# A change to a kernel

A Trainium2 kernel in Tile for eight cores. Each change is traced through the code before it is run; then its result is given, and at the end why.

## The inputs

From the reference program:

~~~python
kernel_name = 'mk_seq_preln_d1_jaxref_r8_008e20'
~~~

The reference program's inputs, by name, type and shape, before any split over the cores:

~~~text
L0_attn_x: bfloat16 [32, 256, 128]
L0_attn_W_in: bfloat16 [512, 128]
L0_attn_conv_w: bfloat16 [256, 1, 4]
L0_attn_conv_b: bfloat16 [256]
L0_attn_W_gate: bfloat16 [96, 256]
L0_attn_W_delta: bfloat16 [256, 64]
L0_attn_delta_bias: bfloat16 [256]
L0_attn_A_log: bfloat16 [256, 16]
L0_attn_D: bfloat16 [256]
L0_attn_W_out: bfloat16 [128, 256]
L0_ffn_gate_w: bfloat16 [8, 128]
L0_ffn_w_gate: bfloat16 [8, 128, 176]
L0_ffn_w_up: bfloat16 [8, 128, 176]
L0_ffn_w_down: bfloat16 [8, 176, 128]
L0_ffn_sw_gate: bfloat16 [128, 352]
L0_ffn_sw_up: bfloat16 [128, 352]
L0_ffn_sw_down: bfloat16 [352, 128]
~~~

## The kernel

This version passes the check below. Lines that stand in the diff are not repeated here, as marked.

~~~python
import numpy as np
import ml_dtypes
import concourse.bass as bass
from concourse import mybir
from concourse.kernels.custom_comms.mesh import tile_mesh_allgather_device
ALU = mybir.AluOpType
AF = mybir.ActivationFunctionType
BF = mybir.dt.bfloat16
F32 = mybir.dt.float32
AX = mybir.AxisListType.X
CORES = ("core_a", "core_b", "hbm")
GROUPS = [list(range(8))]
H2 = 2
NG = 2
S = 16
E = 8
FE = 176
NF = E * FE
NSH = 352
def input_shard_spec():
    return {"L0_attn_x": (CORES, None, None)}
def kernel(tc, ins, outs):
    nc = tc.nc
    out = outs[0][:, :, :]
    V, G, A, PE, SP = nc.vector, nc.gpsimd, nc.scalar, nc.tensor, nc.sync
    I = {k[3:]: v[(slice(None),) * len(v.shape)] for k, v in ins.items()}
    x_d = I["attn_x"]
    cst = np.zeros((128, 192), np.float32)
    cst[:, :128] = np.eye(128)
    cst[:, 128:] = np.tile(np.eye(64), (2, 1))
    cst_d = nc.inline_tensor(cst.astype(ml_dtypes.bfloat16), name="cst")
# ... lines 32 to 38 stand in the diff
        tc.tile_pool(name="psy", bufs=2, space=bass.MemoryType.PSUM) as py,
# ... lines 40 to 52 stand in the diff
        win = wp.tile([128, 4, 128], BF, name="win")
        A.dma_start(out=win[:], in_=I["attn_W_in"].rearrange("(a p) d -> p a d", p=128))
        cw = wp.tile([128, 2, 4], BF, name="cw")
        A.dma_start(out=cw[:], in_=I["attn_conv_w"].rearrange("(a p) o k -> p a (o k)", p=128))
        wg_ = wp.tile([96, 256], BF, name="wgate")
        SP.dma_start(out=wg_[:], in_=I["attn_W_gate"])
        wd_ = wp.tile([128, 2, 64], BF, name="wdelta")
        SP.dma_start(out=wd_[:], in_=I["attn_W_delta"].rearrange("(a p) r -> p a r", p=128))
        rows = wp.tile([1, 2, 256], BF, name="rows")
        SP.dma_start(out=rows[:, 0, :], in_=I["attn_conv_b"].unsqueeze(0))
        SP.dma_start(out=rows[:, 1, :], in_=I["attn_delta_bias"].unsqueeze(0))
        alog = wp.tile([128, 2, S], BF, name="alog")
# ... lines 65 to 135 stand in the diff
            e0 = (128 * j) // FE
            e1 = (128 * j + 127) // FE
            if e0 == e1:
                segs.append([(e0, None)])
            else:
# ... lines 141 to 201 stand in the diff
                    PE.matmul(pz[:], wz[:, a, m * 128:(m + 1) * 128], u[g][:, a], start=(a == 0), stop=False)
# ... lines 203 to 354 stand in the diff
~~~

## The check

Each version is built for the chip and then run in the instruction-level simulator with its race detector on. The run must end, and the outputs must be finite and agree with the reference within bounds. A version can fail by a data race, a semaphore race, a deadlock, NaN or inf, wrong values, a read of memory that it has not written, or a refusal by the build. The simulator fills memory that was never written with NaN and refuses most reads of bytes that still belong to an earlier tile. Tile gives a tile its slot at its first write; tiles of one tag take their slots in the order in which the code first writes them, while other ready work may be reordered; a deadlock over slots is found when the kernel is built. The race detector takes semaphore waits and drains, with what follows from them, as order. Queue order serves between TensorE's matmuls and transposes, except in the row-tile case below; on another engine it does not order a compute instruction's write after an earlier compute instruction's read, whatever the distance. It also counts as data races, when nothing orders them, two engines on one PSUM bank and 32-partition quadrant, reads included; two matmuls from different row tiles of one tiling mode into one bank and quadrant; and two Pool instructions in which different Q7 cores both read or both write the same 16 partitions, the cores being counted from each operand's start partition. A wait on an engine's compute instruction covers its earlier compute instructions. Most reads of SBUF or PSUM bytes last written under another tensor's name are refused, padding included.

## Change 1, to the kernel above

~~~diff
--- before.py
+++ after.py
@@ -32,7 +32,7 @@
     with (
         tc.tile_pool(name="w", bufs=1) as wp,
         tc.tile_pool(name="act", bufs=1) as ap,
-        tc.tile_pool(name="rot", bufs=4) as rp,
+        tc.tile_pool(name="rot", bufs=2) as rp,
         tc.tile_pool(name="dr", bufs=1, space=bass.MemoryType.DRAM) as dp,
         tc.tile_pool(name="psx", bufs=2, space=bass.MemoryType.PSUM) as px,
         tc.tile_pool(name="psm", bufs=4, space=bass.MemoryType.PSUM) as pm,
@@ -40,13 +40,12 @@
     ):
         def mm_bank(name, dt=F32, cols=512):
             return pm.tile([128, cols], dt, name=name, tag="mm")
-        xt = []
-        for g in range(NG):
-            t = wp.tile([128, 4, 128], BF, name=f"x{g}")
+        xt = [wp.tile([128, 4, 128], BF, name=f"x{g}") for g in range(NG)]
+        def load_x(g):
             for q in range(2):
-                SP.dma_start(out=t[64 * q:64 * q + 64],
-                             in_=x_d[2 * g + q].rearrange("(b p) d -> p b d", p=64))
-            xt.append(t)
+                SP.dma_start(out=xt[g][64 * q:64 * q + 64].rearrange("p b d -> p (b d)"),
+                             in_=x_d[2 * g + q].rearrange("(t b) d -> t (b d)", b=4))
+        load_x(0)
         cs = wp.tile([128, 192], BF, name="cs")
         A.dma_start(out=cs[:], in_=cst_d[:, :])
         ident = cs[:, :128]
@@ -65,71 +64,101 @@
         A.dma_start(out=alog[:], in_=I["attn_A_log"].rearrange("(a p) s -> p a s", p=128))
         dsk = wp.tile([128, 2], BF, name="dsk")
         A.dma_start(out=dsk[:], in_=I["attn_D"].rearrange("(a p) -> p a", p=128))
+        load_x(1)
         wo_ = wp.tile([128, 256], BF, name="wout")
         SP.dma_start(out=wo_[:], in_=I["attn_W_out"])
         gw_ = wp.tile([8, 128], BF, name="gw")
         SP.dma_start(out=gw_[:], in_=I["ffn_gate_w"])
-        wg = wp.tile([128, NF + NSH], BF, name="wg")
+        xr = []
+        for n in range(4):
+            t = wp.tile([128, 2, 128], BF, name=f"xr{n}")
+            SP.dma_start(out=t[:].rearrange("p c d -> p (c d)"), in_=x_d[n].rearrange("(t c) d -> t (c d)", c=2))
+            xr.append(t)
+        wg = wp.tile([128, 14 * 128], BF, name="wg")
+        wu = wp.tile([128, 14 * 128], BF, name="wu")
+        wdn = wp.tile([128, 14, 128], BF, name="wdn")
+        G.memset(wg[:, NF + NSH:], 0.0)
+        G.memset(wu[:, NF + NSH:], 0.0)
+        G.memset(wdn[96:, 13, :], 0.0)
         SP.dma_start(out=wg[:, :NF].rearrange("d (e f) -> d e f", e=E),
                      in_=I["ffn_w_gate"].rearrange("e d f -> d e f"))
-        SP.dma_start(out=wg[:, NF:], in_=I["ffn_sw_gate"])
-        wu = wp.tile([128, NF + NSH], BF, name="wu")
+        SP.dma_start(out=wg[:, NF:NF + NSH], in_=I["ffn_sw_gate"])
         SP.dma_start(out=wu[:, :NF].rearrange("d (e f) -> d e f", e=E),
                      in_=I["ffn_w_up"].rearrange("e d f -> d e f"))
-        SP.dma_start(out=wu[:, NF:], in_=I["ffn_sw_up"])
-        wdn = wp.tile([128, 14, 128], BF, name="wdn")
+        SP.dma_start(out=wu[:, NF:NF + NSH], in_=I["ffn_sw_up"])
         SP.dma_start(out=wdn[:, :11, :], in_=I["ffn_w_down"].rearrange("e f d -> (e f) d")
                      .rearrange("(j p) d -> p j d", p=128))
         SP.dma_start(out=wdn[:, 11:13, :], in_=I["ffn_sw_down"][:256].rearrange("(j p) d -> p j d", p=128))
         SP.dma_start(out=wdn[:96, 13, :], in_=I["ffn_sw_down"][256:])
+        xnT = [ap.tile([128, 2, 259], BF, name=f"xnT{g}") for g in range(NG)]
+        u = [ap.tile([128, 2, 512], BF, name=f"u{g}") for g in range(NG)]
+        so = [ap.tile([128, 2, 2, 256], BF, name=f"so{g}") for g in range(NG)]
+        dl = [ap.tile([128, 2, 512], BF, name=f"dl{g}") for g in range(NG)]
+        du = [ap.tile([128, 2, 512], BF, name=f"du{g}") for g in range(NG)]
+        duT = [ap.tile([128, 4, 2, 128], BF, name=f"duT{g}") for g in range(NG)]
+        dgb = [ap.tile([128, 4, S, 64], BF, name=f"dgb{g}") for g in range(NG)]
+        cbc = [ap.tile([128, 2, S, 256], BF, name=f"cbc{g}") for g in range(NG)]
+        yg = [ap.tile([128, 2, 256], BF, name=f"yg{n}") for n in range(4)]
+        for g in range(NG):
+            G.memset(xnT[g][:, :, 0:3], 0.0)
         ones = wp.tile([1, 512], BF, name="ones")
         V.memset(ones[:], 1.0)
         npow = wp.tile([128, 4], F32, name="npow")
         V.memset(npow[:], -0.5)
-        cwf = wp.tile([128, 2, 4], F32, name="cwf")
-        V.tensor_copy(out=cwf[:], in_=cw[:])
+        def nat(ap_):
+            return ap_.rearrange("p (b q t) -> p q b t", b=4, q=2)
+        def tim(ap_):
+            return ap_.rearrange("p q (t b) -> p q b t", b=4)
+        def ln_stats(src, nb):
+            st = rp.tile([128, nb, 6], F32, name="st")
+            mv = rp.tile([128, nb, 2], F32, name="mv")
+            for b in range(nb):
+                V.bn_stats(out=st[:, b, :], in_=src[:, b, :])
+            for b in range(nb):
+                V.bn_aggr(out=mv[:, b, :], in_=st[:, b, :])
+            ve = rp.tile([128, nb], F32, name="ve")
+            V.tensor_scalar(out=ve[:], in0=mv[:, :, 1], scalar1=1e-5, scalar2=None, op0=ALU.add)
+            rs = rp.tile([128, nb], F32, name="rs")
+            G.tensor_tensor(out=rs[:], in0=ve[:], in1=npow[:, :nb], op=ALU.pow)
+            return mv, rs
         wint = wp.tile([128, 4, 256], BF, name="wint")
-        for a in range(2):
-            ps = mm_bank("ps_wint")
-            dg = rp.tile([128, 4, 128], BF, name="dgk", bufs=2)
-            for k in range(4):
-                V.tensor_scalar(out=dg[:, k, :], in0=ident, scalar1=cwf[:, a, k:k + 1], scalar2=None, op0=ALU.mult)
-            PE.matmul(ps[:], win[:, a, :], dg[:].rearrange("p k h -> p (k h)"), start=True, stop=True)
-            A.copy(wint[:, :, a * 128:(a + 1) * 128], ps[:].rearrange("p (k h) -> p k h", k=4))
         wot = wp.tile([128, 2, 128], BF, name="wot")
-        pt = mm_bank("pt1", BF, 1024)
-        for a in range(2):
-            PE.transpose(pt[:, a * 128:(a + 1) * 128], win[:, 2 + a, :], ident)
-        for a in range(2):
-            PE.transpose(pt[:, 256 + a * 96:256 + a * 96 + 96], wg_[:, a * 128:(a + 1) * 128], ident[:96, :96])
-        for a in range(2):
-            PE.transpose(pt[:, 512 + a * 128:512 + (a + 1) * 128], wo_[:, a * 128:(a + 1) * 128], ident)
-        PE.transpose(pt[:, 768:776], gw_[:], ident[:8, :8])
-        A.copy(wot[:], pt[:, :256].rearrange("p (a h) -> p a h", a=2))
         wbc = wp.tile([128, 2, 32], BF, name="wbc")
-        A.copy(wbc[:], pt[:, 256:448].rearrange("p (a h) -> p a h", a=2)[:, :, 64:96])
+        wz = wp.tile([128, 2, 256], BF, name="wz")
+        nega = wp.tile([128, 2, S], F32, name="nega")
+        ddiag = wp.tile([128, 2, 128], BF, name="ddiag")
+        def prep_in():
+            cwf = wp.tile([128, 2, 4], F32, name="cwf")
+            V.tensor_copy(out=cwf[:], in_=cw[:])
+            for a in range(2):
+                ps = mm_bank("ps_wint")
+                dg = rp.tile([128, 4, 128], BF, name="dgk")
+                for k in range(4):
+                    V.tensor_scalar(out=dg[:, k, :], in0=ident, scalar1=cwf[:, a, k:k + 1], scalar2=None, op0=ALU.mult)
+                PE.matmul(ps[:], win[:, a, :], dg[:].rearrange("p k h -> p (k h)"), start=True, stop=True)
+                A.copy(wint[:, :, a * 128:(a + 1) * 128], ps[:].rearrange("p (k h) -> p k h", k=4))
+        def prep_gate():
+            pt2 = mm_bank("pt2", BF, 1024)
+            for a in range(2):
+                PE.transpose(pt2[:64, a * 128:(a + 1) * 128], wd_[:, a, :], ident)
+            for a in range(2):
+                PE.transpose(pt2[:, 256 + a * 96:256 + a * 96 + 96], wg_[:, a * 128:(a + 1) * 128], ident[:96, :96])
+            for a in range(2):
+                PE.transpose(pt2[:, 512 + a * 128:512 + (a + 1) * 128], win[:, 2 + a, :], ident)
+            wdt = wp.tile([64, 256], BF, name="wdt")
+            V.tensor_copy(out=wdt[:], in_=pt2[:64, :256])
+            V.tensor_copy(out=wbc[:], in_=pt2[:, 256:448].rearrange("p (a h) -> p a h", a=2)[:, :, 64:96])
+            V.tensor_copy(out=wot[:], in_=pt2[:, 512:768].rearrange("p (a h) -> p a h", a=2))
+            psd = mm_bank("psd")
+            for a in range(2):
+                PE.matmul(psd[:, a * 256:(a + 1) * 256], wg_[:64, a * 128:(a + 1) * 128], wdt[:], start=True, stop=True)
+            A.copy(wz[:], psd[:].rearrange("p (a h) -> p a h", a=2))
+            A.activation(nega[:], alog[:], AF.Exp)
+            V.tensor_scalar(out=nega[:], in0=nega[:], scalar1=-1.0, scalar2=None, op0=ALU.mult)
         wout = wp.tile([128, 2, 128], BF, name="woutT")
-        V.tensor_copy(out=wout[:], in_=pt[:, 512:768].rearrange("p (a h) -> p a h", a=2))
-        gwt = wp.tile([128, 8], BF, name="gwt")
-        V.tensor_copy(out=gwt[:], in_=pt[:, 768:776])
-        pt2 = mm_bank("pt2", BF, 1024)
-        for a in range(2):
-            PE.transpose(pt2[:64, a * 128:(a + 1) * 128], wd_[:, a, :], ident)
-        wdt = wp.tile([64, 256], BF, name="wdt")
-        V.tensor_copy(out=wdt[:], in_=pt2[:64, :256])
-        psd = mm_bank("psd")
-        for a in range(2):
-            PE.matmul(psd[:, a * 256:(a + 1) * 256], wg_[:64, a * 128:(a + 1) * 128], wdt[:], start=True, stop=True)
-        wz = wp.tile([128, 2, 256], BF, name="wz")
-        A.copy(wz[:], psd[:].rearrange("p (a h) -> p a h", a=2))
-        dskf = wp.tile([128, 2], F32, name="dskf")
-        V.tensor_copy(out=dskf[:], in_=dsk[:])
-        ddiag = wp.tile([128, 2, 128], BF, name="ddiag")
-        for a in range(2):
-            V.tensor_scalar(out=ddiag[:, a, :], in0=ident, scalar1=dskf[:, a:a + 1], scalar2=None, op0=ALU.mult)
-        nega = wp.tile([128, 2, S], F32, name="nega")
-        A.activation(nega[:], alog[:], AF.Exp)
-        V.tensor_scalar(out=nega[:], in0=nega[:], scalar1=-1.0, scalar2=None, op0=ALU.mult)
+        gwc = wp.tile([128, 2, 8], BF, name="gwc")
+        wog = wp.tile([128, 2, 2, 8], BF, name="wog")
+        xrT = wp.tile([128, 4, 2, 128], BF, name="xrT")
         segs = []
         nsplit = 0
         for j in range(11):
@@ -141,61 +170,80 @@
                 segs.append([(e0, nsplit), (e1, nsplit + 1)])
                 nsplit += 2
         wuz = wp.tile([128, nsplit, 128], BF, name="wuz")
-        G.memset(wuz[:], 0.0)
-        for j in range(11):
-            for e, z in segs[j]:
-                if z is not None:
-                    lo = max(128 * j, e * FE)
-                    hi = min(128 * j + 128, (e + 1) * FE)
-                    G.tensor_copy(out=wuz[:, z, lo - 128 * j:hi - 128 * j], in_=wu[:, lo:hi])
-        xnT = [ap.tile([128, 2, 259], BF, name=f"xnT{g}") for g in range(NG)]
-        for g in range(NG):
-            G.memset(xnT[g][:, :, 0:3], 0.0)
-        u = [ap.tile([128, 2, 512], BF, name=f"u{g}") for g in range(NG)]
-        so = [ap.tile([128, 2, 2, 256], BF, name=f"so{g}") for g in range(NG)]
-        dl = [ap.tile([128, 2, 512], BF, name=f"dl{g}") for g in range(NG)]
-        du = [ap.tile([128, 2, 512], BF, name=f"du{g}") for g in range(NG)]
-        duT = [ap.tile([128, 4, 2, 128], BF, name=f"duT{g}") for g in range(NG)]
-        dgb = [ap.tile([128, 4, S, 64], BF, name=f"dgb{g}") for g in range(NG)]
-        cbc = [ap.tile([128, 2, S, 256], BF, name=f"cbc{g}") for g in range(NG)]
-        yg = [ap.tile([128, 2, 512], BF, name=f"yg{g}") for g in range(NG)]
-        def qt(ap_):
-            return ap_.rearrange("p (b q t) -> p q b t", b=4, q=2)
-        def bqt(ap_):
-            return ap_.rearrange("p (q b t) -> p q b t", b=4, q=2)
-        def layernorm(src, dst):
-            st = rp.tile([128, 4, 6], F32, name="st", bufs=2)
-            mv = rp.tile([128, 4, 2], F32, name="mv", bufs=2)
+        def prep_late():
+            dskf = wp.tile([128, 2], F32, name="dskf")
+            V.tensor_copy(out=dskf[:], in_=dsk[:])
+            for a in range(2):
+                V.tensor_scalar(out=ddiag[:, a, :], in0=ident, scalar1=dskf[:, a:a + 1], scalar2=None, op0=ALU.mult)
+            gs = wp.tile([8, 1], F32, name="gs")
+            V.tensor_reduce(out=gs[:], in_=gw_[:], axis=AX, op=ALU.add)
+            V.tensor_scalar(out=gs[:], in0=gs[:], scalar1=1.0 / 128, scalar2=None, op0=ALU.mult)
+            gf = wp.tile([8, 128], F32, name="gf")
+            V.tensor_scalar(out=gf[:], in0=gw_[:], scalar1=gs[:], scalar2=None, op0=ALU.subtract)
+            gh = wp.tile([8, 2, 128], BF, name="gh")
+            V.tensor_copy(out=gh[:, 0, :], in_=gf[:])
+            V.tensor_tensor(out=gh[:, 1, :], in0=gf[:], in1=gh[:, 0, :], op=ALU.subtract)
+            pt = mm_bank("pt1", BF, 1024)
+            for a in range(2):
+                PE.transpose(pt[:, a * 128:(a + 1) * 128], wo_[:, a * 128:(a + 1) * 128], ident)
+            for i in range(2):
+                PE.transpose(pt[:, 256 + 8 * i:264 + 8 * i], gh[:, i, :], ident[:8, :8])
+            V.tensor_copy(out=wout[:], in_=pt[:, :256].rearrange("p (a h) -> p a h", a=2))
+            V.tensor_copy(out=gwc[:], in_=pt[:, 256:272].rearrange("p (i e) -> p i e", i=2))
+            pw = mm_bank("pw")
+            for a in range(2):
+                for i in range(2):
+                    PE.matmul(pw[:, a * 8:a * 8 + 8], wo_[:, a * 128:(a + 1) * 128], gwc[:, i, :], start=(i == 0), stop=(i == 1))
+            for a in range(2):
+                V.tensor_copy(out=wog[:, a, 0, :], in_=pw[:, a * 8:a * 8 + 8])
+                V.tensor_tensor(out=wog[:, a, 1, :], in0=pw[:, a * 8:a * 8 + 8], in1=wog[:, a, 0, :], op=ALU.subtract)
+            px_ = mm_bank("pxr", BF, 1024)
+            for n in range(4):
+                for c in range(2):
+                    PE.transpose(px_[:, (2 * n + c) * 128:(2 * n + c + 1) * 128], xr[n][:, c, :], ident)
+            A.copy(xrT[:].rearrange("p n c t -> p (n c t)"), px_[:])
+            G.memset(wuz[:], 0.0)
+            for j in range(11):
+                for e, z in segs[j]:
+                    if z is not None:
+                        lo = max(128 * j, e * FE)
+                        hi = min(128 * j + 128, (e + 1) * FE)
+                        G.tensor_copy(out=wuz[:, z, lo - 128 * j:hi - 128 * j], in_=wu[:, lo:hi])
+        def stage_a(g, hook=None):
+            mv, rs = ln_stats(xt[g], 4)
+            xn = rp.tile([128, 4, 128], BF, name="xn")
             for b in range(4):
-                V.bn_stats(out=st[:, b, :], in_=src[:, b, :])
-            for b in range(4):
-                V.bn_aggr(out=mv[:, b, :], in_=st[:, b, :])
-            ve = rp.tile([128, 4], F32, name="ve", bufs=2)
-            V.tensor_scalar(out=ve[:], in0=mv[:, :, 1], scalar1=1e-5, scalar2=None, op0=ALU.add)
-            rs = rp.tile([128, 4], F32, name="rs", bufs=2)
-            G.tensor_tensor(out=rs[:], in0=ve[:], in1=npow[:], op=ALU.pow)
-            for b in range(4):
-                V.tensor_scalar(out=dst[:, b, :], in0=src[:, b, :], scalar1=mv[:, b, 0:1], scalar2=rs[:, b:b + 1],
+                V.tensor_scalar(out=xn[:, b, :], in0=xt[g][:, b, :], scalar1=mv[:, b, 0:1], scalar2=rs[:, b:b + 1],
                                 op0=ALU.subtract, op1=ALU.mult)
-        def stage_a(g):
-            xn = rp.tile([128, 4, 128], BF, name="xn", bufs=2)
-            layernorm(xt[g], xn)
             tp = mm_bank("tpx", BF, 1024)
             for b in range(4):
                 PE.transpose(tp[:, b * 128:(b + 1) * 128], xn[:, b, :], ident)
-            A.copy(xnT[g][:, :, 3:].rearrange("p q (b t) -> p b q t", b=4),
-                   tp[:, :512].rearrange("p (b q t) -> p b q t", b=4, q=2))
+            A.copy(tim(xnT[g][:, :, 3:]), nat(tp[:, :512]))
+            if hook:
+                hook()
             for a in range(2):
                 pu = mm_bank("pu")
                 for k in range(4):
                     PE.matmul(pu[:], wint[:, k, a * 128:(a + 1) * 128], xnT[g][:, :, k:k + 256],
                               start=(k == 0), stop=False)
                 PE.matmul(pu[:], rows[:, 0, a * 128:(a + 1) * 128], ones[:], start=False, stop=True)
-                A.activation(qt(u[g][:, a]), bqt(pu[:]), AF.Silu)
+                A.activation(nat(u[g][:, a]), tim(pu[:].rearrange("p (q t) -> p q t", q=2)), AF.Silu)
             for a in range(2):
                 po = mm_bank("po")
                 PE.matmul(po[:], wot[:, a, :], xnT[g][:, :, 3:], start=True, stop=True)
                 A.activation(so[g][:, a], po[:].rearrange("p (q t) -> p q t", q=2), AF.Silu)
+            pb = mm_bank("pb")
+            for b in range(4):
+                for a in range(2):
+                    PE.matmul(pb[:, b * S:(b + 1) * S], u[g][:, a, b * 128:(b + 1) * 128], wbc[:, a, :16],
+                              start=(a == 0), stop=(a == 1))
+            bT = rp.tile([128, 4, S], BF, name="bT")
+            V.tensor_copy(out=bT[:], in_=pb[:, :64].rearrange("p (b s) -> p b s", b=4))
+            for b in range(4):
+                for s0, s1, eng in ((0, 4, V), (4, 16, G)) if g == 0 else ((0, 16, G),):
+                    eng.tensor_tensor(out=dgb[g][:, b, s0:s1],
+                                      in0=cs[:, 128:].unsqueeze(1).broadcast_to([128, s1 - s0, 64]),
+                                      in1=bT[:, b, s0:s1].unsqueeze(2).broadcast_to([128, s1 - s0, 64]), op=ALU.mult)
             for m in range(2):
                 pz = mm_bank("pz")
                 for a in range(2):
@@ -203,152 +251,165 @@
                 PE.matmul(pz[:], rows[:, 1, m * 128:(m + 1) * 128], ones[:], start=False, stop=True)
                 A.activation(dl[g][:, m], pz[:], AF.Softplus)
                 V.tensor_tensor(out=du[g][:, m], in0=dl[g][:, m], in1=u[g][:, m], op=ALU.mult)
+            td = mm_bank("td", BF, 1024)
+            for a in range(2):
+                for b in range(4):
+                    PE.transpose(td[:, (a * 4 + b) * 128:(a * 4 + b + 1) * 128], du[g][:, a, b * 128:(b + 1) * 128], ident)
+                V.tensor_copy(out=duT[g][:, :, a, :], in_=td[:, a * 512:(a + 1) * 512].rearrange("p (b h) -> p b h", b=4))
             pc = mm_bank("pc")
             for a in range(2):
                 PE.matmul(pc[:S, :], wbc[:, a, 16:32], u[g][:, a], start=(a == 0), stop=(a == 1))
-            csb = rp.tile([S, 512], BF, name="csb", bufs=2)
-            A.copy(csb[:], pc[:S, :])
-            cdr = dp.tile([S, 512], BF, name=f"cdr{g}")
-            SP.dma_start(out=cdr[:], in_=csb[:])
+            csb = rp.tile([S, 2, 256], BF, name="csb")
+            A.copy(tim(csb[:]), nat(pc[:S, :]))
+            cdr = dp.tile([2, S, 256], BF, name=f"cdr{g}")
+            SP.dma_start(out=cdr[:, :, :].rearrange("q s t -> s q t"), in_=csb[:])
             for q in range(2):
-                SP.dma_start(out=cbc[g][:, q].rearrange("p s (b t) -> p s b t", b=4),
-                             in_=cdr[:, :].rearrange("s (b q t) -> q s b t", b=4, q=2)[q].unsqueeze(0).broadcast_to([128, S, 4, 64]))
-            pb = mm_bank("pb")
-            for b in range(4):
-                for a in range(2):
-                    PE.matmul(pb[:, b * S:(b + 1) * S], u[g][:, a, b * 128:(b + 1) * 128], wbc[:, a, :16],
-                              start=(a == 0), stop=(a == 1))
-            bT = rp.tile([128, 4, S], BF, name="bT", bufs=2)
-            V.tensor_copy(out=bT[:], in_=pb[:, :64].rearrange("p (b s) -> p b s", b=4))
-            V.tensor_tensor(out=dgb[g][:].rearrange("p b s t -> p (b s) t"),
-                            in0=cs[:, 128:].unsqueeze(1).broadcast_to([128, 64, 64]),
-                            in1=bT[:].rearrange("p b s -> p (b s)").unsqueeze(2).broadcast_to([128, 64, 64]),
-                            op=ALU.mult)
-            td = mm_bank("td", BF, 1024)
-            for b in range(4):
-                for a in range(2):
-                    PE.transpose(td[:, (b * 2 + a) * 128:(b * 2 + a + 1) * 128],
-                                 du[g][:, a, b * 128:(b + 1) * 128], ident)
-            A.copy(duT[g][:].rearrange("p b a h -> p (b a h)"), td[:])
-        def stage_b(g, a):
-            fs = []
+                SP.dma_start(out=cbc[g][:, q], in_=cdr[q].unsqueeze(0).broadcast_to([128, S, 256]))
+        fs = {}
+        def exps(g, a):
             for s4 in range(S // 4):
-                f = rp.tile([128, 2, 4, 256], BF, name="f", bufs=5)
-                fs.append(f)
+                f = rp.tile([128, 2, 4, 256], BF, name="f", bufs=12)
+                fs[g, a, s4] = f
                 for s in range(4):
-                    A.activation(f[:, :, s, :].rearrange("p q (b t) -> p q b t", b=4), qt(dl[g][:, a]), AF.Exp,
+                    A.activation(tim(f[:, :, s, :]), nat(dl[g][:, a]), AF.Exp,
                                  scale=nega[:, a, 4 * s4 + s:4 * s4 + s + 1])
                 G.memset(f[:, :, :, 0:1], 0.0)
-            yp = py.tile([128, 2, 256], F32, name="yp", tag="y")
+        def stage_b(g, q, a):
+            yp = py.tile([128, 256], F32, name="yp", tag="y")
             for sp in range(S // 2):
-                hs = rp.tile([128, 2, 2, 256], BF, name="hs", bufs=4)
-                ch = rp.tile([128, 2, 2, 256], BF, name="ch", bufs=6)
-                for q in range(2):
-                    xb = px.tile([128, 2, 256], F32, name="xb", tag="x")
-                    for b in range(4):
-                        PE.matmul(xb[:, :, b * 64:(b + 1) * 64], duT[g][64 * q:64 * q + 64, b, a, :],
-                                  dgb[g][64 * q:64 * q + 64, b, 2 * sp:2 * sp + 2, :], start=True, stop=True)
-                    sl = slice(2 * sp, 2 * sp + 2)
-                    V.tensor_tensor_scan(out=hs[:, q].rearrange("p s t -> p (s t)"),
-                                         data0=fs[sp // 2][:, q, 2 * (sp % 2):2 * (sp % 2) + 2].rearrange("p s t -> p (s t)"),
-                                         data1=xb[:].rearrange("p s t -> p (s t)"),
-                                         initial=0.0, op0=ALU.mult, op1=ALU.add)
-                    G.tensor_tensor(out=ch[:, q], in0=hs[:, q], in1=cbc[g][:, q, sl], op=ALU.mult)
-                for s in (2 * sp, 2 * sp + 1):
-                    PE.matmul(yp[:], ident, ch[:, :, s % 2, :], start=(s == 0), stop=False)
-            PE.matmul(yp[:], ddiag[:, a, :], qt(u[g][:, a]), start=False, stop=True)
-            V.tensor_tensor(out=qt(yg[g][:, a]), in0=yp[:].rearrange("p q (b t) -> p q b t", b=4),
-                            in1=so[g][:, a].rearrange("p q (b t) -> p q b t", b=4), op=ALU.mult)
-        def stage_c(g):
+                xb = px.tile([128, 2, 256], F32, name="xb", tag="x")
+                for b in range(4):
+                    PE.matmul(xb[:].rearrange("p s (t b) -> p s b t", b=4)[:, :, b, :], duT[g][64 * q:64 * q + 64, b, a, :],
+                              dgb[g][64 * q:64 * q + 64, b, 2 * sp:2 * sp + 2, :], start=True, stop=True)
+                hs = rp.tile([128, 2, 256], BF, name="hs", bufs=4)
+                ch = rp.tile([128, 2, 256], BF, name="ch", bufs=5)
+                V.tensor_tensor_scan(out=hs[:].rearrange("p s t -> p (s t)"),
+                                     data0=fs[g, a, sp // 2][:, q, 2 * (sp % 2):2 * (sp % 2) + 2].rearrange("p s t -> p (s t)"),
+                                     data1=xb[:].rearrange("p s t -> p (s t)"),
+                                     initial=0.0, op0=ALU.mult, op1=ALU.add)
+                G.tensor_tensor(out=ch[:], in0=hs[:], in1=cbc[g][:, q, 2 * sp:2 * sp + 2], op=ALU.mult)
+                for s in range(2):
+                    PE.matmul(yp[:], ident, ch[:, s, :], start=(sp == 0 and s == 0), stop=False)
+            PE.matmul(yp[:].rearrange("p (t b) -> p b t", b=4), ddiag[:, a, :], nat(u[g][:, a])[:, q], start=False, stop=True)
+            V.tensor_tensor(out=yg[2 * g + q][:, a], in0=yp[:], in1=so[g][:, a, q], op=ALU.mult)
+        def stage_c(n, fast):
+            ygc = yg[n][:].rearrange("p a (t c) -> p a c t", c=2)
             p1 = mm_bank("p1")
-            for b in range(4):
+            for c in range(2):
                 for a in range(2):
-                    PE.matmul(p1[:, b * 128:(b + 1) * 128], yg[g][:, a, b * 128:(b + 1) * 128], wout[:, a, :],
-                              start=(a == 0), stop=False)
-                PE.matmul(p1[:, b * 128:(b + 1) * 128], ident, xt[g][:, b, :], start=False, stop=True)
-            x1 = rp.tile([128, 4, 128], F32, name="x1", bufs=2)
-            A.copy(x1[:], p1[:].rearrange("p (b d) -> p b d", b=4))
-            xn = rp.tile([128, 4, 128], BF, name="xn2", bufs=2)
-            layernorm(x1, xn)
+                    PE.matmul(p1[:, c * 128:(c + 1) * 128], ygc[:, a, c, :], wout[:, a, :], start=(a == 0), stop=False)
+                PE.matmul(p1[:, c * 128:(c + 1) * 128], ident, xr[n][:, c, :], start=False, stop=True)
+            pl = mm_bank("pl")
+            for c in range(2):
+                k = 0
+                for i in range(2):
+                    for a in range(2):
+                        PE.matmul(pl[:, c * 8:c * 8 + 8], ygc[:, a, c, :], wog[:, a, i, :], start=(k == 0), stop=False)
+                        k += 1
+                    PE.matmul(pl[:, c * 8:c * 8 + 8], xrT[:, n, c, :], gwc[:, i, :], start=False, stop=(i == 1))
+            x1 = rp.tile([128, 2, 128], F32, name="x1")
+            A.copy(x1[:], p1[:, :256].rearrange("p (b d) -> p b d", b=2))
+            mv, rs = ln_stats(x1, 2)
+            xn = rp.tile([128, 2, 128], BF, name="xn2")
+            for b in range(2):
+                V.tensor_scalar(out=xn[:, b, :], in0=x1[:, b, :], scalar1=mv[:, b, 0:1], scalar2=rs[:, b:b + 1],
+                                op0=ALU.subtract, op1=ALU.mult)
             tp = mm_bank("tp2", BF, 1024)
-            for b in range(4):
+            for b in range(2):
                 PE.transpose(tp[:, b * 128:(b + 1) * 128], xn[:, b, :], ident)
-            xT = rp.tile([128, 512], BF, name="xT", bufs=2)
-            A.copy(xT[:], tp[:, :512])
-            pl = mm_bank("pl")
-            for b in range(4):
-                PE.matmul(pl[:, b * 8:(b + 1) * 8], xT[:, b * 128:(b + 1) * 128], gwt[:], start=True, stop=True)
-            lg = rp.tile([128, 4, 8], F32, name="lg", bufs=2)
-            V.tensor_copy(out=lg[:], in_=pl[:, :32].rearrange("p (b e) -> p b e", b=4))
-            mx = rp.tile([128, 4, 8], F32, name="mx", bufs=2)
-            for b in range(4):
+            xT = rp.tile([128, 256], BF, name="xT")
+            A.copy(xT[:], tp[:, :256])
+            lg = rp.tile([128, 2, 8], F32, name="lg")
+            V.tensor_tensor(out=lg[:], in0=pl[:, :16].rearrange("p (b e) -> p b e", b=2),
+                            in1=rs[:].unsqueeze(2).broadcast_to([128, 2, 8]), op=ALU.mult)
+            mx = rp.tile([128, 2, 8], F32, name="mx")
+            for b in range(2):
                 V.max(out=mx[:, b, :], in_=lg[:, b, :])
-            ls = rp.tile([128, 4, 8], F32, name="ls", bufs=2)
-            V.tensor_tensor(out=ls[:], in0=lg[:], in1=mx[:, :, 0:1].broadcast_to([128, 4, 8]), op=ALU.subtract)
-            ex = rp.tile([128, 4, 8], F32, name="ex", bufs=2)
+            ls = rp.tile([128, 2, 8], F32, name="ls")
+            V.tensor_tensor(out=ls[:], in0=lg[:], in1=mx[:, :, 0:1].broadcast_to([128, 2, 8]), op=ALU.subtract)
+            ex = rp.tile([128, 2, 8], F32, name="ex")
             A.activation(ex[:], ls[:], AF.Exp)
-            mk = rp.tile([128, 4, 8], F32, name="mk", bufs=2)
-            V.tensor_tensor(out=mk[:], in0=lg[:], in1=mx[:, :, 1:2].broadcast_to([128, 4, 8]), op=ALU.is_ge)
-            em = rp.tile([128, 4, 8], F32, name="em", bufs=2)
+            mk = rp.tile([128, 2, 8], F32, name="mk")
+            V.tensor_tensor(out=mk[:], in0=lg[:], in1=mx[:, :, 1:2].broadcast_to([128, 2, 8]), op=ALU.is_ge)
+            em = rp.tile([128, 2, 8], F32, name="em")
             V.tensor_tensor(out=em[:], in0=mk[:], in1=ex[:], op=ALU.mult)
-            zz = rp.tile([128, 2, 4], F32, name="zz", bufs=2)
+            zz = rp.tile([128, 2, 2], F32, name="zz")
             V.tensor_reduce(out=zz[:, 0, :], in_=ex[:], axis=AX, op=ALU.add)
             V.tensor_reduce(out=zz[:, 1, :], in_=em[:], axis=AX, op=ALU.add)
-            den = rp.tile([128, 4], F32, name="den", bufs=2)
+            den = rp.tile([128, 2], F32, name="den")
             V.scalar_tensor_tensor(out=den[:], in0=zz[:, 0, :], scalar=1e-20, in1=zz[:, 1, :], op0=ALU.mult, op1=ALU.add)
-            rd = rp.tile([128, 4], F32, name="rd", bufs=2)
+            rd = rp.tile([128, 2], F32, name="rd")
             V.reciprocal(out=rd[:], in_=den[:])
-            cm = rp.tile([128, 4, 8], BF, name="cm", bufs=2)
-            V.scalar_tensor_tensor(out=cm[:], in0=em[:], scalar=2.5, in1=rd[:].unsqueeze(2).broadcast_to([128, 4, 8]),
+            cm = rp.tile([128, 2, 8], BF, name="cm")
+            V.scalar_tensor_tensor(out=cm[:], in0=em[:], scalar=2.5, in1=rd[:].unsqueeze(2).broadcast_to([128, 2, 8]),
                                    op0=ALU.mult, op1=ALU.mult)
-            tc_ = mm_bank("tcm", BF, 1024)
-            for b in range(4):
-                PE.transpose(tc_[:8, b * 128:(b + 1) * 128], cm[:, b, :], ident)
-            cmT = rp.tile([8, 512], BF, name="cmT", bufs=2)
-            V.tensor_copy(out=cmT[:], in_=tc_[:8, :512])
-            cmd = dp.tile([8, 512], BF, name=f"cmd{g}")
-            SP.dma_start(out=cmd[:], in_=cmT[:])
-            cmb = rp.tile([128, 8, 512], BF, name="cmb", bufs=1)
-            SP.dma_start(out=cmb[:], in_=cmd[:, :].unsqueeze(0).broadcast_to([128, 8, 512]))
-            xc = rp.tile([128, 8, 512], BF, name="xc", bufs=1)
-            for e in range(E):
-                V.tensor_tensor(out=xc[:, e, :], in0=xT[:], in1=cmb[:, e, :], op=ALU.mult)
-            hT = rp.tile([128, 14, 512], BF, name="hT", bufs=1)
-            for j in (11, 12, 13, 0, 1, 2, 3, 4, 5, 6, 7, 8, 9, 10):
-                m = 96 if j == 13 else 128
+            xc = rp.tile([128, 8, 256], BF, name="xc", bufs=1)
+            if fast:
+                for e in range(0, E, 2):
+                    pcb = mm_bank("pcb")
+                    for i in range(2):
+                        for c in range(2):
+                            PE.matmul(pcb[:, (2 * i + c) * 128:(2 * i + c + 1) * 128],
+                                      cm[:, c, e + i:e + i + 1].broadcast_to([128, 128]), ident, start=True, stop=True)
+                    V.tensor_tensor(out=xc[:, e:e + 2, :], in0=xT[:].unsqueeze(1).broadcast_to([128, 2, 256]),
+                                    in1=pcb[:].rearrange("p (e t) -> p e t", e=2), op=ALU.mult)
+            else:
+                tcm = mm_bank("tcm", BF, 1024)
+                for c in range(2):
+                    PE.transpose(tcm[:8, c * 128:(c + 1) * 128], cm[:, c, :], ident)
+                cmT = rp.tile([8, 256], BF, name="cmT")
+                V.tensor_copy(out=cmT[:], in_=tcm[:8, :256])
+                cmd = dp.tile([8, 256], BF, name=f"cmd{n}")
+                SP.dma_start(out=cmd[:], in_=cmT[:])
+                cmb = rp.tile([128, 8, 256], BF, name="cmb", bufs=1)
+                SP.dma_start(out=cmb[:], in_=cmd[:, :].unsqueeze(0).broadcast_to([128, 8, 256]))
+                V.tensor_tensor(out=xc[:], in0=xT[:].unsqueeze(1).broadcast_to([128, 8, 256]), in1=cmb[:], op=ALU.mult)
+            hT = rp.tile([128, 14, 256], BF, name="hT")
+            for jp in (6, 0, 1, 2, 3, 4, 5):
                 pg = mm_bank("pg")
-                PE.matmul(pg[:m], wg[:, j * 128:j * 128 + m], xT[:], start=True, stop=True)
-                sg = rp.tile([128, 512], BF, name="sg")
-                A.activation(sg[:m], pg[:m], AF.Silu)
                 pu = mm_bank("pup")
-                if j >= 11:
-                    PE.matmul(pu[:m], wu[:, j * 128:j * 128 + m], xT[:], start=True, stop=True)
-                else:
-                    for i, (e, z) in enumerate(segs[j]):
-                        w = wu[:, j * 128:(j + 1) * 128] if z is None else wuz[:, z, :]
-                        PE.matmul(pu[:], w, xc[:, e, :], start=(i == 0), stop=(i == len(segs[j]) - 1))
-                V.tensor_tensor(out=hT[:m, j, :], in0=sg[:m], in1=pu[:m], op=ALU.mult)
-            pd = py.tile([128, 4, 128], F32, name="pd", tag="y")
-            for b in range(4):
+                for i in range(2):
+                    j = 2 * jp + i
+                    PE.matmul(pg[:, i * 256:(i + 1) * 256], wg[:, j * 128:(j + 1) * 128], xT[:], start=True, stop=True)
+                sg = rp.tile([128, 512], BF, name="sg", bufs=4)
+                A.activation(sg[:], pg[:], AF.Silu)
+                for i in range(2):
+                    j = 2 * jp + i
+                    o = pu[:, i * 256:(i + 1) * 256]
+                    if j >= 11:
+                        PE.matmul(o, wu[:, j * 128:(j + 1) * 128], xT[:], start=True, stop=True)
+                    else:
+                        for z_, (e, z) in enumerate(segs[j]):
+                            w = wu[:, j * 128:(j + 1) * 128] if z is None else wuz[:, z, :]
+                            PE.matmul(o, w, xc[:, e, :], start=(z_ == 0), stop=(z_ == len(segs[j]) - 1))
+                V.tensor_tensor(out=hT[:, 2 * jp:2 * jp + 2, :].rearrange("p j t -> p (j t)"), in0=sg[:], in1=pu[:], op=ALU.mult)
+            pd = py.tile([128, 2, 128], F32, name="pd", tag="y")
+            for c in range(2):
                 for j in range(14):
-                    m = 96 if j == 13 else 128
-                    PE.matmul(pd[:, b, :], hT[:m, j, b * 128:(b + 1) * 128], wdn[:m, j, :], start=(j == 0), stop=(j == 13))
-            res = rp.tile([128, 4, 128], BF, name="res", bufs=2)
+                    PE.matmul(pd[:, c, :], hT[:, j, c * 128:(c + 1) * 128], wdn[:, j, :], start=(j == 0), stop=(j == 13))
+            res = rp.tile([128, 2, 128], BF, name="res")
             V.tensor_tensor(out=res[:], in0=pd[:], in1=x1[:], op=ALU.add)
-            every = rp.tile([128, 8, 512], BF, name="every", bufs=1)
-            tile_mesh_allgather_device(tc, every[:], res[:].rearrange("p b d -> p (b d)"), "R p f -> S p R f",
+            every = rp.tile([128, 8, 256], BF, name="every", bufs=1)
+            tile_mesh_allgather_device(tc, every[:], res[:].rearrange("p c d -> p (c d)"), "R p f -> S p R f",
                                        replica_groups=GROUPS)
-            o4 = out.rearrange("(r n) (b t) d -> n t r b d", n=4, b=4)
-            for q in range(2):
-                for r2 in range(2):
-                    eng = SP if r2 == 0 else A
-                    for r in range(4 * r2, 4 * r2 + 4):
-                        eng.dma_start(out=o4[2 * g + q, :, r], in_=every[64 * q:64 * q + 64, r, :].rearrange("t (b d) -> t b d", b=4))
-        stage_a(0)
+            SP.dma_start(out=out.rearrange("(r n) (t c) d -> n t r (c d)", n=4, c=2)[n], in_=every[:])
+        prep_in()
+        stage_a(0, hook=prep_gate)
+        exps(0, 0)
+        stage_b(0, 0, 0)
+        exps(0, 1)
+        prep_late()
         stage_a(1)
-        stage_b(0, 0)
-        stage_b(0, 1)
-        stage_c(0)
-        stage_b(1, 0)
-        stage_b(1, 1)
-        stage_c(1)
+        stage_b(0, 0, 1)
+        stage_c(0, False)
+        exps(1, 0)
+        stage_b(0, 1, 0)
+        stage_b(0, 1, 1)
+        stage_c(1, False)
+        exps(1, 1)
+        stage_b(1, 0, 0)
+        stage_b(1, 0, 1)
+        stage_c(2, False)
+        stage_b(1, 1, 0)
+        stage_b(1, 1, 1)
+        stage_c(3, True)
~~~

### Trace

1. The diff in order.
   - Pool "rot" goes from 4 default slots to 2, and explicit `bufs=2` arguments vanish.
   - x is loaded by `load_x(g)` as "(t b) d -> t (b d)". New `xr` tiles hold residual rows, and `wg`, `wu`, `wdn` get zero padding.
   - `ln_stats` replaces `layernorm`. Weight preparation splits into `prep_in`, `prep_gate` and `prep_late`; `gwc`, `wog` and `xrT` are new.
   - `stage_a` takes a hook, stores time as (t b), splits `dgb` over V and G, and copies `td` in halves.
   - `exps` is split from `stage_b(g, q, a)`, with tag "f" at 12 slots. `stage_c(n, fast)` works per sequence.
   - The calls at the end are reordered.

2. Space, in bytes per partition.
   - Pool "w": weights and constants sum to 32224, with `wuz` at 14 splits of 256 (j = 1, 2, 4, 5, 6, 8, 9 split).
   - Pool "act": xnT 2112; u, so, dl, du, duT 4096 each; dgb 16384; cbc 32768; yg 4096. This makes 75840.
   - Pool "rot": statistics tags 384, dgk 2048, xn 2048, bT 256, csb 2048, f 12 × 4096 = 49152, hs 4096, ch 5120, x1 2048, xn2 1024, xT 1024, small routing tags 1024, xc 4096, cmT 1024, cmb 4096, hT 14336, sg 4096, res 1024, every 4096. This makes 103040.
   - The total is 211104. The Trainium skill's SBUF page gives about 208 KiB usable, 212992. It fits by about 1,700 bytes on these lines; whether the gather helper takes SBUF is not printed.
   - PSUM is 2 + 4 + 2 = 8 banks.

3. Does the new time order agree everywhere? `xt[g]` partition 64q+t, block b holds token 4t+b. `tp` columns are (b q t); `tim(xnT[g][:, :, 3:])` puts each at 4t+b, so the convolution slices `k:k+256` are true time shifts. `u` is written back through `nat`, hence (b q t). The output of `xb` uses "p s (t b) -> p s b t", stride 4, so block b lands at 4t+b. For t = 0, 31, 63 and b = 1 the columns are 1, 125, 253. `f`, `cbc` and `so` are also in time order, and `yg` columns split as (t c) match `xr` rows "(t c) d". The orders agree.

4. Could accumulation groups cut each other? In `pl`, the first matmul has k = 0 and start, then five follow without it, and the last has i == 1 with stop; c = 1 starts afterwards. The PSUM page says a first matmul clears the whole bank's bits, but the c = 0 group is complete and its data stays. `pw`, `p1`, `pd` and `pb` likewise run one group after another. The `xb` matmuls each start and never accumulate, so their strided columns are safe.

5. Could `td` collide when V copies half a = 0 while TensorE writes half a = 1 of the same bank? Both are accesses to one tile; Tile's bank tracking serializes two engines on one bank. This closes. One `xb` tile sees only one row tile (rows 64q), and a slot passes on only after the scan has read it.

6. Can "f" run out of slots? `exps(0,0)`, `exps(0,1)` and `exps(1,0)` take 12. `exps(1,1)` needs the four of (0,0), whose last readers are in `stage_b(0, 1, 0)`, written earlier. In the FFN loop `pg` and `pup` alternate over four "mm" slots and each `pg` is freed by its Silu. No cycle appears.

7. Padding: j = 13 covers columns 1664 to 1791. `G.memset(wg[:, NF + NSH:], 0.0)` covers 1760 to 1791, the same for `wu`, and `wdn[96:, 13, :]` is zeroed, so the full 128-row uses in `stage_c` read written bytes. `xnT[:, :, 0:3]` is zeroed before `stage_a`.

8. Who writes each prepared weight before its first read, now that preparation is in functions?
   - `wint`: `prep_in()`, the first call. `wot`, `wbc`, `wz`, `nega`: `prep_gate`, run by `hook()` ahead of their first uses in `stage_a(0)`. These close.
   - `wout`, `gwc`, `wog`, `xrT`, `wuz`: `prep_late()`, before `stage_c(0, False)`. These close.
   - `ddiag`: the tile is made at the top level with no write. Its sole writer is in `prep_late`: `V.tensor_scalar(out=ddiag[:, a, :], in0=ident, scalar1=dskf[:, a:a + 1], ...)`.

9. Where is `ddiag` first read? `stage_b` ends with `PE.matmul(yp[:].rearrange(...), ddiag[:, a, :], nat(u[g][:, a])[:, q], start=False, stop=True)`. The call order is `prep_in()`, `stage_a(0, hook=prep_gate)`, `exps(0, 0)`, `stage_b(0, 0, 0)`, `exps(0, 1)`, `prep_late()`. So `stage_b(0, 0, 0)`, with a = 0, reads `ddiag[:, 0, :]` before any line has written it. Could the scheduler hoist the write? Dependencies are traced in code order: the later write is a write after this read, so it must follow rather than precede it. In the old code the write stood before all stages; that order is what the move removes. The tile has had no first write and thus no slot when TensorE reads it.

10. Weighing: the orders, PSUM groups and slots hold, and the printed space total fits. The `ddiag` read precedes its only write on every schedule, so it is certain and should be met first, as a read of memory never written. It may surface at build, since an unwritten tile has no slot yet, but its nature is the same. The forecast is failure by an unwritten read.

Verdict before the run: it reads memory that it has not written, or goes out of bounds (chance of passing: 4 in 100).

### Result

The version read memory that it had not written, or went out of bounds.

~~~text
concourse.bass_interp.WorkerFailure: Worker process crashed during simulation: 1 (exit code 1), 2 (exit code 1), 3 (exit code 1), 4 (exit code 1), 5 (exit code 1), 6 (exit code 1), 7 (exit code 1), 8 (exit code 1)
Worker 1 raised RuntimeError: Attempt to read data for sbuf tensor ddiag_193 (id: 52) accessed memory that's uninitialized
(The other workers' errors are in this exception's `raised`, and on stderr.)
~~~

## Trying a fix

Steps 8 and 9 found this fault: the message's `ddiag_193`, an sbuf tensor, is the `ddiag` tile whose read before its only writer they trace. A repair must put the `dskf` and `ddiag` writes ahead of `stage_b(0, 0, 0)`; `prep_gate` does that while the rest of `prep_late` stays late.

~~~diff
--- before.py
+++ after.py
@@ -156,4 +156,8 @@
             A.activation(nega[:], alog[:], AF.Exp)
             V.tensor_scalar(out=nega[:], in0=nega[:], scalar1=-1.0, scalar2=None, op0=ALU.mult)
+            dskf = wp.tile([128, 2], F32, name="dskf")
+            V.tensor_copy(out=dskf[:], in_=dsk[:])
+            for a in range(2):
+                V.tensor_scalar(out=ddiag[:, a, :], in0=ident, scalar1=dskf[:, a:a + 1], scalar2=None, op0=ALU.mult)
         wout = wp.tile([128, 2, 128], BF, name="woutT")
         gwc = wp.tile([128, 2, 8], BF, name="gwc")
@@ -172,8 +176,4 @@
         wuz = wp.tile([128, nsplit, 128], BF, name="wuz")
         def prep_late():
-            dskf = wp.tile([128, 2], F32, name="dskf")
-            V.tensor_copy(out=dskf[:], in_=dsk[:])
-            for a in range(2):
-                V.tensor_scalar(out=ddiag[:, a, :], in0=ident, scalar1=dskf[:, a:a + 1], scalar2=None, op0=ALU.mult)
             gs = wp.tile([8, 1], F32, name="gs")
             V.tensor_reduce(out=gs[:], in_=gw_[:], axis=AX, op=ALU.add)
~~~

`prep_gate` runs inside `stage_a(0)`, so both halves of `ddiag` are written before every `stage_b`, and `dsk` is loaded earlier still. No tile is added, so the space total stands. A hidden second fault is the main risk: `G.memset(wdn[96:, 13, :], 0.0)` starts at partition 96, so Pool core 0 writes partitions that core 6 writes in the neighbouring memsets. That keeps the chance well below certainty. Chance of passing: 62 in 100.

The patched version passed the check.

The run confirms the cause and the move: with `ddiag` written in `prep_gate` the check passes, though the patched version was not run on a chip. It reported no race over the Pool memsets that the forecast feared. The patch cures the fault. It gives up a small part of the change: the four lines are no longer deferred past `stage_a(0)`. They could also stand just before `stage_b(0, 0, 0)`.

## Why change 1 failed

The rule comes from the code and the message: a dependency follows the order in which the calls are traced, so a write called later cannot supply an earlier read. In the passing kernel before the change, the write stood in straight-line preparation ahead of every stage.

A chip would meet the fault too (not run): the code has TensorE multiply whatever bytes lie there into `yp`, which feeds `yg`, so the skip term `attn_D` would be wrong for the first sequence's a = 0 half.

The trace in hindsight. The forecast before the first run was right. Steps 8 and 9 decided it, by listing the writer of each prepared weight and following the call order.

One slip: step 8 puts the first uses of all four `prep_gate` tiles in `stage_a(0)`, but outside `prep_gate` `nega` is first read by the activations of `exps(0, 0)`. That call comes later still, so the order holds.

Step 2's sum recounts: 32224 + 75840 + 103040 = 211104, which leaves about 1,700 bytes of the about 208 KiB. The fit still hung on the unprinted gather helper; the simulation started, so the build found space. Step 10's doubt whether the build would object first is settled: the simulator reported it. Steps 9 and 10 took the tile to have no slot at that read; the message reports a read of memory under the tile's name, so the build had given it an address.

To carry over. When preparation code moves into functions called between stages, list for each tile made outside them the call that first writes it and the first call that reads it, and compare their order in the call list.
